# A change to a kernel

A Trainium2 kernel in raw Bass. Each change is traced through the code before it is run; then its result is given, and at the end why.

## The inputs

From the reference program:

~~~python
kernel_name = 'mk_gnn_ffn_d1_gnn_r32_2bf8f6'
~~~

The reference program's inputs, by name, type and shape:

~~~text
x: float32 [50000, 768]
src: int32 [25000]
dst: int32 [25000]
L0_gnn_W: float32 [64, 64]
L0_gnn_attn_l: float32 [1, 12, 64]
L0_gnn_attn_r: float32 [1, 12, 64]
L0_gnn_W_res: float32 [64, 64]
L0_ffn_moe0_W1: float32 [768, 96]
L0_ffn_moe0_b1: float32 [96]
L0_ffn_moe0_W2: float32 [96, 768]
L0_ffn_moe0_b2: float32 [768]
L0_ffn_A1_W: float32 [5, 768, 96]
L0_ffn_A1_b: float32 [5, 96]
L0_ffn_A2_W: float32 [5, 96, 768]
L0_ffn_A2_b: float32 [5, 768]
L0_ffn_G_W: float32 [6, 768, 2]
L0_ffn_mids: int32 [64]
~~~

## The kernel

This version passes the check below. Parts that the changes do not touch are left out, as marked.

~~~python
import numpy as np
import concourse.bass as bass
from concourse import mybir
from contextlib import ExitStack
N_NODES = 50000
N_EDGES = 25000
D = 768
HEADS = 12
DH = D // HEADS
HID = 96
NCLS = 6
NEXP = 5
P = 128
NC = D // P
HC = P // DH
PAIR = 2
U = 196
XR = 14
GR = 7
NT = -(-N_NODES // (P * U)) * U
NQ = NT // PAIR
NP = NT * P
G = 7
BODY = 2 * G
EC = -(-N_EDGES // (P * BODY)) * BODY
NG = EC // G
NB = EC // BODY
EP = EC * P
HG = G * HEADS
EH = EC // 2
FTW = P + HC
PAD_NODE = NP - 1
NO_ROW = 1 << 20
BIG = 1e30
EPS = 1e-5
N_MEMSETS = 10
SLOPE = 0.2
L_NORM = 8
L_TR = 9
L_FT = 10
L_MSG = 20
L_SUM = 21
L_AGG = 22
NBLK = 3
BLK = 4 * P
L_BASE = 3
L_RES = 4
L_Y = 5
L_SQ = 6
L_N2 = 9
L_T2 = 10
L_UP = 12
L_DOWN = 14
L_OUT = 15
L_XT = 3
L_ST = 20
GT0 = [[0, 1, 0, 0, 1, 0], [0, 1, 0, 0, 0, 1], [0, 0, 1, 0, 1, 0],
       [0, 0, 1, 0, 0, 1], [0, 0, 0, 1, 1, 0], [0, 0, 0, 1, 0, 1]]
PAIRS = [[(j - 1, k - 1) for j in range(1, 6) for k in range(1, 6) if j != k and g[j] and g[k]] for g in GT0]
def turns(eng, n, drain):
    yield 0
    yield 1
    if n > 2:
        with eng.Fori(2, n) as b:
            yield b
    for b in range(drain):
        yield n + b
def settle(eng):
    eng.nop(nofuse=True)
def exists(t, n):
    return not isinstance(t, int) or 0 <= t < n
def at_least(eng, sem, value):
    if not isinstance(value, int) or value > 0:
        eng.wait_ge(sem, value)
def gnn_ffn_kernel(nc, x, x_cols, edges, dst_next, dst_prev, dst_ends, chunk_base, sel_heads,
# ... lines 76 to 79 left out
    ALU = mybir.AluOpType
    ACT = mybir.ActivationFunctionType
    AX = mybir.AxisListType
    ds = bass.ds
    with ExitStack() as ctx:
        def sb(name, shape, dt=f32):
            return ctx.enter_context(nc.sbuf_tensor(name, shape, dt))
        def sem(name):
            return ctx.enter_context(nc.semaphore(name))
        agg_d = nc.dram_tensor("agg_scratch", [EP, D], f32).ap()
        tab_d = nc.dram_tensor("tab_scratch", [HG, NG, 4], f32).ap()
        row_d = nc.dram_tensor("row_scratch", [NP, 1], i32).ap()
        cls_d = nc.dram_tensor("cls_scratch", [NCLS, D], f32).ap()
        arena = sb("arena", [P, 42920])
        def part(lo, *shape, rows=P):
            size = 1
            for s in shape:
                size *= s
            flat = arena[0:rows, lo:lo + size]
            if len(shape) == 2:
                return flat.rearrange("p (a b) -> p a b", b=shape[1])
            if len(shape) == 3:
                return flat.rearrange("p (a b c) -> p a b c", b=shape[1], c=shape[2])
            return flat
# ... lines 104 to 106 left out
        mask_ring = part(32424, BODY, P)
        both_t = part(34216, 2, 2 * D)
        agg_ring = part(37544, G, D)
        x_ring = part(0, XR, D)
# ... lines 111 to 114 left out
        t2 = part(38400, 2, NC, PAIR * P)
        junk = part(35328, 2, D)
        cls_x = part(36864, PAIR, D, rows=NCLS // PAIR)
        a1_sb = part(0, NC, NEXP, HID)
        a2_sb = part(2880, NEXP, D, rows=HID + 1)
        co = part(6720, 3, D, rows=NCLS)
# ... lines 121 to 133 left out
        pens = part(34216, 2, EC, rows=HEADS)
        m_run = part(34608, EC + 1, rows=HEADS)
        t_run = part(34806, EC + 1, rows=HEADS)
        gap = part(35004, 4, EC, rows=HEADS)
        coef = part(35788, 4, EC, rows=HEADS)
        w2_sb = part(21504, D, rows=HID + 1)
        w_dup = part(22272, P, rows=DH)
# ... lines 141 to 145 left out
        ident = sb("ident", [P, P])
# ... lines 147 to 149 left out
        v_sb = sb("v_sb", [P, NC * (2 * HEADS + 2)])
# ... lines 151 to 153 left out
        w1_sb = sb("w1_sb", [P, NC, HID])
# ... lines 155 to 157 left out
        h_hi = sb("h_hi", [HID + 1, 2, PAIR * P], f32r)
# ... lines 159 to 164 left out
        dstbf = sb("dstbf", [P, EC])
        same_f = sb("same_f", [P, EC])
        dst_slot = sb("dst_slot", [P, 2, G])
        same_x = sb("same_x", [P, 2, HG])
# ... lines 169 to 189 left out
        bn1 = sb("bn1", [P, 2, 2, 6])
        mv1 = sb("mv1", [P, XR // PAIR, 3])
        s_st = sb("s_st", [P, XR // PAIR, PAIR])
        q_st = sb("q_st", [P, XR // PAIR, 3])
        ve_n = sb("ve_n", [P, XR // PAIR, 4])
# ... lines 195 to 203 left out
        ps = ctx.enter_context(nc.psum_tensor("ps", [P, 8, 512], f32))
        def sums(b, co):
            return sum2_ps if isinstance(b, int) and co > EC - L_SUM + L_FT and (EC - 1 - co) % 2 == 1 else sum_ps
        def twice(b, co):
            return 1 if isinstance(b, int) and co > EC - L_SUM + L_FT + 1 else 0
        def pair(n):
            return ps[:, 2 * n:2 * n + 2, :].rearrange("p a b -> p (a b)")[:, 0:D]
# ... lines 211 to 215 left out
        cnt_ps = ps[0:EH, 7, 2 * P:2 * P + 2]
        dst_ps, a2_ps = ps[:, 7, 2 * P:3 * P], ps[:, 7, 3 * P:3 * P + HEADS]
        l_const = sem("l_const")
        l_edges = sem("l_edges")
        s_memset = sem("s_memset")
# ... lines 221 to 228 left out
        s_cnt = sem("s_cnt")
# ... lines 230 to 243 left out
        s_dsl = sem("s_dsl")
        s_norm = sem("s_norm")
        s_tds = sem("s_tds")
# ... lines 247 to 252 left out
        s_mask = sem("s_mask")
        s_leak = sem("s_leak")
        s_ert = sem("s_ert")
# ... lines 256 to 269 left out
        s_sum = sem("s_sum")
        s_eo = sem("s_eo")
        d_agg = [sem(f"d_agg{u}") for u in range(G)]
# ... lines 273 to 291 left out
        d_x = [sem(f"d_x{u}") for u in range(XR // PAIR)]
# ... lines 293 to 295 left out
        s_bn1 = sem("s_bn1")
        s_ag1 = sem("s_ag1")
        s_sum1 = sem("s_sum1")
        s_sq1 = sem("s_sq1")
        s_ven = sem("s_ven")
        s_rn = sem("s_rn")
# ... lines 302 to 304 left out
        s_y = sem("s_y")
        s_sq2 = sem("s_sq2")
        s_n2 = sem("s_n2")
        s_tp2 = sem("s_tp2")
        s_te2 = sem("s_te2")
# ... lines 310 to 319 left out
        s_clst = sem("s_clst")
# ... lines 321 to 332 left out
        agg_v = agg_d.rearrange("(c p) d -> c p d", p=P)
        tail_v = agg_d.rearrange("(i c e) d -> c i e d", i=2, e=P)
        NCONST = 10
        VW = 2 * HEADS + 2
        OFF = 2 * HEADS
        block = ctx.enter_context(nc.Block())
        @block.sync
        def _(sp):
# ... lines 341 to 344 left out
            sp.dma_start(wgv[:, :, 0:P], w_gnn_bd[:, None, :].to_broadcast([P, NC, P])).then_inc(l_const, 16)
            sp.dma_start(wr_bd[:], w_res_bd).then_inc(l_const, 16)
            sp.dma_start(w1_sb[:], w1.rearrange("(c p) h -> p c h", p=P)).then_inc(l_const, 16)
            sp.dma_start(b1_sb[:], b1.rearrange("(p a) -> p a", a=1)).then_inc(l_const, 16)
            sp.dma_start(w2_sb[0:HID, :], w2).then_inc(l_const, 16)
            sp.dma_start(w2_sb[HID:HID + 1, :], b2.rearrange("(a c) -> a c", a=1)).then_inc(l_const, 16)
# ... lines 351 to 355 left out
            for b in turns(sp, NB, 2):
                for i in range(BODY):
                    co_ = BODY * b + i - L_AGG
                    if exists(co_, EC):
                        v = (i - L_AGG) % G
                        sp.wait_ge(s_eo, co_ + 1)
                        sp.dma_start(agg_v[ds(co_, 1)].rearrange("a p d -> p (a d)"), agg_ring[:, v, :])\
                            .then_inc(d_agg[v], 16)
# ... lines 364 to 373 left out
            for b in turns(sp, NT // U, 1):
                for u in range(U):
                    t = b * U + u
                    if u % PAIR == 0 and exists(t, NT):
# ... lines 378 to 381 left out
                        at_least(sp, s_y, t - XR + PAIR)
# ... lines 383 to 423 left out
        def _(pool):
# ... lines 425 to 470 left out
            for u in range(G):
                pool.wait_ge(d_agg[u], 16 * (EC // G))
# ... lines 473 to 486 left out
            for b in turns(pool, NT // U, 1):
                for u in range(U):
# ... lines 489 to 502 left out
                    if exists(ty, NT):
                        v = (u - L_N2) % XR
                        w = (v // PAIR + 4) % (XR // PAIR)
                        k = v % PAIR
                        pool.wait_ge(s_rn, b * (U // PAIR) + (u - L_N2) // PAIR + 4)
# ... lines 508 to 523 left out
                    if u % PAIR == 0 and exists(q - 1, NQ + 3):
# ... lines 525 to 529 left out
        def _(act):
# ... lines 531 to 571 left out
            act.wait_ge(s_gap, 1)
            nc.scalar.activation(gap, gap, ACT.Exp).then_inc(s_gexp, 1)
            for u in range(G):
                act.wait_ge(d_agg[u], 16 * (EC // G))
# ... lines 576 to 579 left out
            for b in turns(act, NT // U, 1):
                for u in range(U):
                    t = b * U + u
                    ts = t - 1
                    if u % PAIR == 0 and exists(ts, NT):
                        v = (u - 1) % XR
                        w = (v // PAIR + 1) % (XR // PAIR)
                        act.wait_ge(s_sum1, b * (U // PAIR) + (u - 1) // PAIR + 1)
                        nc.scalar.activation(junk[:, 0, :], x_ring[:, v, :], ACT.Square, bias=mv1[:, w, 2:3],
                                             scale=-1.0, accum_out=q_st[:, w, 0:1]).then_inc(s_sq1, 1)
                    tb_ = t - L_T2
                    if exists(tb_, NT):
# ... lines 592 to 594 left out
                        nc.scalar.activation(t2[:, v, :, k * P:(k + 1) * P], pair(0).rearrange("p (c n) -> p c n", c=NC),
                                             ACT.Copy).then_inc(s_te2, 1)
                        if isinstance(b, int) and tb_ < PAIR:
                            act.wait_ge(s_te2, tb_ + 1)
                            nc.scalar.activation(cls_t[:, :, tb_:NCLS:PAIR],
                                                 t2[:, v, :, k * P:k * P + NCLS // PAIR], ACT.Copy).then_inc(s_clst, 1)
                    tq = t - L_SQ
                    if exists(tq, NT):
                        v = (u - L_SQ) % XR
                        w = (v // PAIR + 4) % (XR // PAIR)
# ... lines 605 to 607 left out
                        nc.scalar.activation(junk[:, 1, :], y_ring[:, v, :], ACT.Square, bias=s_st[:, w, k:k + 1],
                                             scale=-float(D), accum_out=q_st[:, w, 1 + k:2 + k]).then_inc(s_sq2, 1)
                    th = b * (U // PAIR) + (u - L_UP - 1) // PAIR
                    if (u - L_UP) % PAIR == 1 and exists(th, NQ):
# ... lines 612 to 616 left out
                        at_least(act, s_down, PAIR * th - PAIR)
                        nc.scalar.activation(h_hi[0:HID, v, :], ps[0:HID, 6 + v, 0:PAIR * P], ACT.Copy).then_inc(s_hhi, 1)
                    if u % PAIR == 1 and exists(t, NT):
                        v = u % XR
                        w = (v // PAIR + 1) % (XR // PAIR)
                        act.wait_ge(d_x[v // PAIR], 32 * (U // XR * b + u // XR + 1))
                        at_least(act, s_sq1, b * (U // PAIR) + u // PAIR)
                        at_least(act, s_base, t - XR + 1)
                        nc.scalar.activation(junk[:, 0, :], x_ring[:, v, :], ACT.Copy, scale=1.0 / D,
                                             accum_out=mv1[:, w, 2:3])\
                            .then_inc(s_sum1, 1)
# ... lines 628 to 635 left out
        def _(pe):
# ... lines 637 to 647 left out
            def transposes(dst, src, done):
                for c in range(NC):
                    last = nc.tensor.transpose(dst[:, c * P:(c + 1) * P], src[:, c * P:(c + 1) * P], ident[:])
                last.then_inc(done, 1)
            for b in turns(pe, NB, 2):
                for i in range(BODY):
# ... lines 654 to 679 left out
                    if exists(ct, EC + 1):
                        at_least(pe, s_mask, ct)
# ... lines 682 to 687 left out
                    if exists(ct, EC):
                        v = (i - L_TR) % BODY
                        pe.wait_ge(s_dsl, 2 * b + (i - L_TR) // G + 1)
                        nc.tensor.transpose(dst_ps, dst_slot[:, v // G, v % G:v % G + 1].to_broadcast([P, P]), ident[:])\
                            .then_inc(s_tds, 1)
# ... lines 693 to 700 left out
                    if (i - 19) % G == 0 and exists(gw_, NG):
                        pe.wait_ge(s_exp, gw_ + 1)
                        pe.wait_ge(s_tot, gw_ + 1)
                        nc.tensor.transpose(w_ps, w_row[:], ident[0:HG, 0:HG])
                        nc.tensor.transpose(den_ps, m_row[:], ident[0:HG, 0:HG]).then_inc(s_wst, 1)
                    if exists(cf, EC):
                        v = (i - L_FT) % 2
# ... lines 708 to 713 left out
                    if exists(co_, EC):
# ... lines 715 to 721 left out
                        nc.tensor.matmul(to[:, 0:4 * P].rearrange("p (a f) -> p a f", f=P), mask_ring[:, v, :],
                                         ft_ring[:, v, 0:4, 0:P], start=True, stop=True)
                        nc.tensor.matmul(to[:, 4 * P:D].rearrange("p (a f) -> p a f", f=P), mask_ring[:, v, :],
                                         ft_ring[:, v, 4:NC, 0:P], start=True, stop=True).then_inc(s_sum, 1)
                    if isinstance(b, int) and c == EC + 14:
                        pe.wait_ge(s_eqf, 1)
# ... lines 728 to 756 left out
            for b in turns(pe, NT // U, 1):
                for u in range(U):
                    t = b * U + u
                    tt = t - L_T2
                    if exists(tt, NT):
                        pe.wait_ge(s_n2, tt + 1)
                        at_least(pe, s_te2, tt)
                        transposes(pair(0), n2[:, (u - L_T2) % 2, :], s_tp2)
                    tu = t - L_UP
                    if exists(tu, NT):
                        q = b * (U // PAIR) + (u - L_UP) // PAIR
                        v, k = (u - L_UP) // PAIR % 2, (u - L_UP) % PAIR
                        if k == 0:
                            pe.wait_ge(s_te2, tu + PAIR)
                            at_least(pe, s_hlo, q - 1)
                        for i in range(k * NC // PAIR, (k + 1) * NC // PAIR):
                            last = nc.tensor.matmul(ps[0:HID, 6 + v, 0:PAIR * P], w1_sb[:, i, :], t2[:, v, i, :],
                                                    start=(i == 0), stop=(i == NC - 1))
# ... lines 775 to 817 left out
        def _(dve):
            done = [0]
            def link_up(ins):
                done[0] += 1
                ins.then_inc(s_dve, 1)
                dve.wait_ge(s_dve, done[0])
            V = nc.vector
            V.memset(ones[:], 1.0).then_inc(s_memset, 1)
            V.memset(v_sb[:], 0.0).then_inc(s_memset, 1)
            V.memset(half[:], -0.5).then_inc(s_memset, 1)
            V.memset(h_hi[HID:HID + 1, :, :].bitcast(f32), 1.0).then_inc(s_memset, 1)
            V.memset(h_lo[HID:HID + 1, :, :].bitcast(f32), 0.0).then_inc(s_memset, 1)
# ... lines 830 to 865 left out
            V.tensor_tensor(w2_lo[:], w2_sb, w2_hi[:].bitcast(f32), ALU.subtract).then_inc(s_wgv, 1)
# ... lines 867 to 872 left out
            def per_head(a):
                return a.rearrange("p (n h) -> p n h", h=HC)
            for b in turns(dve, NB, 2):
                for i in range(BODY):
# ... lines 877 to 887 left out
                    gv = 2 * b + (i - 7) // G
# ... lines 889 to 894 left out
                    if k == 1 and exists(gn, NG):
# ... lines 896 to 900 left out
                        at_least(dve, s_ert, gn - 1)
                        V.tensor_copy(dst_slot[:, w, :], dstbf[:, ds(G * gn, G)])
                        V.tensor_copy(same_x[:, w, :].rearrange("p (g h) -> p g h", h=HEADS),
                                      same_f[:, ds(G * gn, G)][:, :, None].to_broadcast([P, G, HEADS])).then_inc(s_dsl, 1)
# ... lines 905 to 911 left out
                    if exists(ca, EC):
# ... lines 913 to 916 left out
                        at_least(dve, d_agg[j], 16 * (2 * b + (i - L_AGG) // G))
                        V.scalar_tensor_tensor(agg_ring[:, j, :].rearrange("p (c f) -> p c f", f=P),
# ... lines 919 to 971 left out
                    ct = c - L_TR
# ... lines 973 to 977 left out
                    if exists(ct, EC):
                        v = (i - L_TR) % BODY
                        w, j = v // G, v % G
                        dve.wait_ge(s_tds, ct + 1)
                        at_least(dve, s_sum, ct - BODY + 1)
                        V.tensor_scalar(mask_ring[:, v, :], dst_ps, dst_slot[:, w, j:j + 1], None,
# ... lines 984 to 1075 left out
            for b in turns(dve, NT // U, 1):
                for u in range(U):
# ... lines 1078 to 1087 left out
                    if exists(ty, NT):
# ... lines 1089 to 1091 left out
                        w4 = (v // PAIR + 4) % (XR // PAIR)
# ... lines 1093 to 1101 left out
                        V.scalar_tensor_tensor(y_ring[:, v, :], pair(1), 0.0, x_ring[:, v, :], ALU.max, ALU.add,
                                               accum_out=s_st[:, w4, k:k + 1]).then_inc(s_y, 1)
                    q = b * (U // PAIR) + u // PAIR
                    if u % PAIR == 0 and exists(q - 1, NQ + 3):
                        w = u // PAIR % (XR // PAIR)
                        if isinstance(q, int):
                            at_least(dve, s_ag1, min(q, NQ))
                            at_least(dve, s_sq1, min(q, NQ))
                            at_least(dve, s_sq2, PAIR * (q - 3))
                        else:
                            dve.wait_ge(s_ag1, q)
                            dve.wait_ge(s_sq1, q)
                            dve.wait_ge(s_sq2, PAIR * (q - 3))
                        V.tensor_scalar(ve_n[:, w, 0:1], mv1[:, w, 1:2], EPS, None, ALU.add)
                        V.tensor_scalar(ve_n[:, w, 1:2], q_st[:, w, 0:1], 1.0 / D, EPS, ALU.mult, ALU.add)
                        V.tensor_scalar(nm_n[:, w, :], s_st[:, w, :], -1.0 / D, None, ALU.mult)
                        V.tensor_scalar(ve_n[:, w, 2:4], q_st[:, w, 1:3], 1.0 / D ** 3, EPS, ALU.mult, ALU.add)\
                            .then_inc(s_ven, 1)
                    if u % PAIR == 0 and exists(t, NT):
                        v = u % XR
                        w = (v // PAIR + 1) % (XR // PAIR)
                        dve.wait_ge(d_x[v // PAIR], 32 * (U // XR * b + u // XR + 1))
                        for h in range(2):
                            V.bn_stats(bn1[:, u // PAIR % 2, h, :], x_ring[:, v, h * (D // 2):(h + 1) * (D // 2)]).then_inc(s_bn1, 1)
                    if u % PAIR == 0 and exists(t, NT):
                        v = u % XR
                        w = (v // PAIR + 1) % (XR // PAIR)
                        dve.wait_ge(s_bn1, 2 * (b * (U // PAIR) + u // PAIR + 1))
                        settle(dve)
                        V.bn_aggr(mv1[:, w, 0:2], bn1[:, u // PAIR % 2, :, :].rearrange("p a b -> p (a b)")).then_inc(s_ag1, 1)
# ... lines 1132 to 1167 left out
def kernel(x, src, dst, L0_gnn_W, L0_gnn_attn_l, L0_gnn_attn_r, L0_gnn_W_res, L0_ffn_moe0_W1, L0_ffn_moe0_b1,
# ... lines 1169 to 1172 left out
    def rows(a, n, fill):
        a = np.asarray(a)
        return np.concatenate([a, np.full((n - a.shape[0],) + a.shape[1:], fill, a.dtype)])
    def block_diagonal(w):
        out = np.zeros((P, P), w.dtype)
        for i in range(HC):
            out[i * DH:(i + 1) * DH, i * DH:(i + 1) * DH] = w.T
        return out
# ... lines 1181 to 1213 left out
    for name, a in arrays.items():
        a = np.ascontiguousarray(a)
        sent[f"in_{name}"] = a
        args.append(nc.dram_tensor(f"in_{name}", a.shape, mybir.dt.from_np(a.dtype), kind="ExternalInput").ap())
    args.append(nc.dram_tensor("out", (NP, D), mybir.dt.float32, kind="ExternalOutput").ap())
# ... lines 1219 to 1222 left out
~~~

## The check

Each version is built for the chip and then run in the instruction-level simulator with its race detector on. The run must end, and the outputs must be finite and agree with the reference within bounds. A version can fail by a data race, a semaphore race, a deadlock, NaN or inf, wrong values, a read of memory that it has not written, or a refusal by the build. The simulator fills memory that was never written with NaN and refuses most reads of bytes that still belong to an earlier tile.

## Change 1, to the kernel above

~~~diff
--- before.py
+++ after.py
@@ -35,23 +35,27 @@
 EPS = 1e-5
 N_MEMSETS = 10
 SLOPE = 0.2
+AR = 2
+LR = 6
+NL = 10
 L_NORM = 8
 L_TR = 9
 L_FT = 10
+L_DT = 20
 L_MSG = 20
 L_SUM = 21
 L_AGG = 22
 NBLK = 3
 BLK = 4 * P
 L_BASE = 3
-L_RES = 4
-L_Y = 5
-L_SQ = 6
-L_N2 = 9
-L_T2 = 10
-L_UP = 12
-L_DOWN = 14
-L_OUT = 15
+L_RES = 6
+L_Y = 7
+L_SQ = 8
+L_N2 = 11
+L_T2 = 12
+L_UP = 14
+L_DOWN = 16
+L_OUT = 17
 L_XT = 3
 L_ST = 20
 GT0 = [[0, 1, 0, 0, 1, 0], [0, 1, 0, 0, 0, 1], [0, 0, 1, 0, 1, 0],
@@ -90,7 +94,7 @@
         tab_d = nc.dram_tensor("tab_scratch", [HG, NG, 4], f32).ap()
         row_d = nc.dram_tensor("row_scratch", [NP, 1], i32).ap()
         cls_d = nc.dram_tensor("cls_scratch", [NCLS, D], f32).ap()
-        arena = sb("arena", [P, 42920])
+        arena = sb("arena", [P, 37288])
         def part(lo, *shape, rows=P):
             size = 1
             for s in shape:
@@ -104,17 +108,17 @@
         xs_ring = part(0, BODY, D)
         xd_ring = part(10752, BODY, D)
         ft_ring = part(21504, BODY, NC, FTW)
-        mask_ring = part(32424, BODY, P)
-        both_t = part(34216, 2, 2 * D)
-        agg_ring = part(37544, G, D)
+        mask_ring = part(32424, 2, P)
+        both_t = part(32680, 2, 2 * D)
+        agg_ring = part(35752, AR, D)
+        agg_last = part(6144, LR, D)
         x_ring = part(0, XR, D)
         xt_ring = part(10752, GR, D)
         g_ring = part(16128, GR, D)
         y_ring = part(21504, XR, D)
         n2 = part(32256, 2, D)
-        t2 = part(38400, 2, NC, PAIR * P)
         junk = part(35328, 2, D)
-        cls_x = part(36864, PAIR, D, rows=NCLS // PAIR)
+        cls_x = part(33792, PAIR, D, rows=NCLS // PAIR)
         a1_sb = part(0, NC, NEXP, HID)
         a2_sb = part(2880, NEXP, D, rows=HID + 1)
         co = part(6720, 3, D, rows=NCLS)
@@ -131,12 +135,14 @@
         o_last = part(22292, 2, D, rows=EH)
         o_first = part(23828, 2, D, rows=EH)
         fix_rows = part(25364, 2, D, rows=EH)
-        pens = part(34216, 2, EC, rows=HEADS)
-        m_run = part(34608, EC + 1, rows=HEADS)
-        t_run = part(34806, EC + 1, rows=HEADS)
-        gap = part(35004, 4, EC, rows=HEADS)
-        coef = part(35788, 4, EC, rows=HEADS)
+        pens = part(32680, 2, EC, rows=HEADS)
+        m_run = part(33072, EC + 1, rows=HEADS)
+        t_run = part(33270, EC + 1, rows=HEADS)
+        gap = part(33468, 4, EC, rows=HEADS)
+        coef = part(34252, 4, EC, rows=HEADS)
         w2_sb = part(21504, D, rows=HID + 1)
+        w1_sb = part(24000, NC, HID)
+        v_sb = part(24600, NC * (2 * HEADS + 2))
         w_dup = part(22272, P, rows=DH)
         dstp = part(22400, EC).bitcast(i32)
         dstn = part(22596, EC).bitcast(i32)
@@ -147,14 +153,16 @@
         wr_bd = sb("wr_bd", [P, P])
         wgv = sb("wgv", [P, NC, FTW])
         attn_sb = sb("attn_sb", [DH, 2 * HEADS])
-        v_sb = sb("v_sb", [P, NC * (2 * HEADS + 2)])
         v2c = sb("v2c", [P, NC, HEADS])
         ones = sb("ones", [P, P])
         sv = sb("sv", [P, 2 * HEADS])
-        w1_sb = sb("w1_sb", [P, NC, HID])
+        w1_hi = sb("w1_hi", [P, NC, HID], f32r)
+        w1_lo = sb("w1_lo", [P, NC, HID], f32r)
         b1_sb = sb("b1_sb", [HID, 1])
         w2_hi = sb("w2_hi", [HID + 1, D], f32r)
         w2_lo = sb("w2_lo", [HID + 1, D], f32r)
+        t2_hi = sb("t2_hi", [P, 2, NC, PAIR * P], f32r)
+        t2_lo = sb("t2_lo", [P, 2, NC, PAIR * P], f32r)
         h_hi = sb("h_hi", [HID + 1, 2, PAIR * P], f32r)
         h_lo = sb("h_lo", [HID + 1, 2, PAIR * P], f32r)
         csr = sb("csr", [P, P])
@@ -187,10 +195,9 @@
         idx_f = sb("idx_f", [EH, 2])
         idx_i = sb("idx_i", [EH, 2], i32)
         nrow = sb("nrow", [P, XR], i32)
-        bn1 = sb("bn1", [P, 2, 2, 6])
         mv1 = sb("mv1", [P, XR // PAIR, 3])
         s_st = sb("s_st", [P, XR // PAIR, PAIR])
-        q_st = sb("q_st", [P, XR // PAIR, 3])
+        q_st = sb("q_st", [P, XR // PAIR, 4])
         ve_n = sb("ve_n", [P, XR // PAIR, 4])
         r_n = sb("r_n", [P, XR // PAIR, 4])
         nm_n = sb("nm_n", [P, XR // PAIR, PAIR])
@@ -206,6 +213,10 @@
             return sum2_ps if isinstance(b, int) and co > EC - L_SUM + L_FT and (EC - 1 - co) % 2 == 1 else sum_ps
         def twice(b, co):
             return 1 if isinstance(b, int) and co > EC - L_SUM + L_FT + 1 else 0
+        def agg_row(b, co, v):
+            if isinstance(b, int) and co >= EC - NL:
+                return agg_last[:, (co - EC + NL) % LR, :]
+            return agg_ring[:, v % AR, :]
         def pair(n):
             return ps[:, 2 * n:2 * n + 2, :].rearrange("p a b -> p (a b)")[:, 0:D]
         ft_ps = ps[:, 3:5, 0:3 * FTW].rearrange("p a (b w) -> p a b w", w=FTW)
@@ -213,7 +224,7 @@
         sum2_ps = ps[:, 3:5, :].rearrange("p a b -> p (a b)")[:, 0:D]
         row_ps = ps[0:HG, 7, 0:2 * P]
         w_ps, den_ps = ps[:, 7, 0:HG], ps[:, 7, P:P + HG]
-        cnt_ps = ps[0:EH, 7, 2 * P:2 * P + 2]
+        cnt_ps = ps[0:EH, 7, 3 * P + 2 * HEADS:3 * P + 2 * HEADS + 2]
         dst_ps, a2_ps = ps[:, 7, 2 * P:3 * P], ps[:, 7, 3 * P:3 * P + HEADS]
         l_const = sem("l_const")
         l_edges = sem("l_edges")
@@ -269,7 +280,7 @@
         s_msg = sem("s_msg")
         s_sum = sem("s_sum")
         s_eo = sem("s_eo")
-        d_agg = [sem(f"d_agg{u}") for u in range(G)]
+        d_agg = [sem(f"d_agg{u}") for u in range(AR)]
         d_tab = sem("d_tab")
         l_tab = sem("l_tab")
         d_last = sem("d_last")
@@ -293,10 +304,8 @@
         d_out = [sem(f"d_out{u}") for u in range(XR // PAIR)]
         d_xt = [sem(f"d_xt{u}") for u in range(GR)]
         d_g = [sem(f"d_g{u}") for u in range(GR)]
-        s_bn1 = sem("s_bn1")
-        s_ag1 = sem("s_ag1")
-        s_sum1 = sem("s_sum1")
-        s_sq1 = sem("s_sq1")
+        s_st1 = sem("s_st1")
+        s_lo2 = sem("s_lo2")
         s_ven = sem("s_ven")
         s_rn = sem("s_rn")
         s_base = sem("s_base")
@@ -344,7 +353,7 @@
             sp.dma_start(attn_sb[:], attn).then_inc(l_const, 16)
             sp.dma_start(wgv[:, :, 0:P], w_gnn_bd[:, None, :].to_broadcast([P, NC, P])).then_inc(l_const, 16)
             sp.dma_start(wr_bd[:], w_res_bd).then_inc(l_const, 16)
-            sp.dma_start(w1_sb[:], w1.rearrange("(c p) h -> p c h", p=P)).then_inc(l_const, 16)
+            sp.dma_start(w1_sb, w1.rearrange("(c p) h -> p c h", p=P)).then_inc(l_const, 16)
             sp.dma_start(b1_sb[:], b1.rearrange("(p a) -> p a", a=1)).then_inc(l_const, 16)
             sp.dma_start(w2_sb[0:HID, :], w2).then_inc(l_const, 16)
             sp.dma_start(w2_sb[HID:HID + 1, :], b2.rearrange("(a c) -> a c", a=1)).then_inc(l_const, 16)
@@ -357,9 +366,9 @@
                 for i in range(BODY):
                     co_ = BODY * b + i - L_AGG
                     if exists(co_, EC):
-                        v = (i - L_AGG) % G
+                        v = (i - L_AGG) % AR
                         sp.wait_ge(s_eo, co_ + 1)
-                        sp.dma_start(agg_v[ds(co_, 1)].rearrange("a p d -> p (a d)"), agg_ring[:, v, :])\
+                        sp.dma_start(agg_v[ds(co_, 1)].rearrange("a p d -> p (a d)"), agg_row(b, co_, v))\
                             .then_inc(d_agg[v], 16)
                     if isinstance(b, int) and co_ == EC - 12:
                         sp.wait_ge(s_ecol, EC)
@@ -379,6 +388,9 @@
                         j = v // PAIR
                         n = U // XR * b + u // XR
                         q = b * (U // PAIR) + u // PAIR
+                        if isinstance(t, int) and t == XR - LR:
+                            for w in range(AR):
+                                sp.wait_ge(d_agg[w], 16 * (EC // AR))
                         at_least(sp, s_y, t - XR + PAIR)
                         settle(sp)
                         sp.dma_start(x_ring[:, v:v + PAIR, :], x_v[ds(q, 1)].rearrange("q p k c -> p (q k) c"))\
@@ -468,8 +480,8 @@
                         w = (i - 12) // G % 2
                         pool.tensor_tensor(r_a[:, w, 1:2 * G:2], ve_a[:, w, 1:2 * G:2], half[:, 0:G], ALU.pow)\
                             .then_inc(s_rpd, 1)
-            for u in range(G):
-                pool.wait_ge(d_agg[u], 16 * (EC // G))
+            for u in range(AR):
+                pool.wait_ge(d_agg[u], 16 * (EC // AR))
             pool.wait_ge(s_idx, 1)
             for n in range(2):
                 pool.indirect_dma_start(o_first[:, n, :], None, agg_d,
@@ -502,9 +514,9 @@
                     ty = t - L_N2
                     if exists(ty, NT):
                         v = (u - L_N2) % XR
-                        w = (v // PAIR + 4) % (XR // PAIR)
+                        w = (v // PAIR + 5) % (XR // PAIR)
                         k = v % PAIR
-                        pool.wait_ge(s_rn, b * (U // PAIR) + (u - L_N2) // PAIR + 4)
+                        pool.wait_ge(s_rn, b * (U // PAIR) + (u - L_N2) // PAIR + 5)
                         at_least(pool, s_tp2, ty - 1)
                         settle(pool)
                         pool.tensor_scalar(n2[:, v % 2, :], y_ring[:, v, :], nm_n[:, w, k:k + 1],
@@ -521,7 +533,7 @@
                                                 bass.IndirectOffsetOnAxis(nrow[:, v:v + 1], 0),
                                                 bounds_check=EP - 1, oob_is_err=False).then_inc(d_g[g], 16)
                     q = b * (U // PAIR) + u // PAIR
-                    if u % PAIR == 0 and exists(q - 1, NQ + 3):
+                    if u % PAIR == 0 and exists(q - 1, NQ + 4):
                         w = u // PAIR % (XR // PAIR)
                         pool.wait_ge(s_ven, q)
                         settle(pool)
@@ -571,8 +583,8 @@
                               tab_d[k * HEADS:(k + 1) * HEADS]).then_inc(l_tab, 16)
             act.wait_ge(s_gap, 1)
             nc.scalar.activation(gap, gap, ACT.Exp).then_inc(s_gexp, 1)
-            for u in range(G):
-                act.wait_ge(d_agg[u], 16 * (EC // G))
+            for u in range(AR):
+                act.wait_ge(d_agg[u], 16 * (EC // AR))
             act.dma_start(o_last, tail_v[:, :, P - 1, :]).then_inc(d_last, 16)
             act.wait_ge(s_keep, 1)
             nc.scalar.activation(keep_b.rearrange("p (a b) e -> p a b e", b=2),
@@ -581,32 +593,32 @@
                 for u in range(U):
                     t = b * U + u
                     ts = t - 1
-                    if u % PAIR == 0 and exists(ts, NT):
-                        v = (u - 1) % XR
+                    if exists(ts, NT):
+                        v, k = (u - 1) % XR, (u - 1) % PAIR
                         w = (v // PAIR + 1) % (XR // PAIR)
-                        act.wait_ge(s_sum1, b * (U // PAIR) + (u - 1) // PAIR + 1)
-                        nc.scalar.activation(junk[:, 0, :], x_ring[:, v, :], ACT.Square, bias=mv1[:, w, 2:3],
-                                             scale=-1.0, accum_out=q_st[:, w, 0:1]).then_inc(s_sq1, 1)
+                        act.wait_ge(s_st1, 2 * t - 1)
+                        nc.scalar.activation(junk[:, 0, :], x_ring[:, v, :], ACT.Square, bias=mv1[:, w, 2 * k:2 * k + 1],
+                                             scale=-1.0, accum_out=q_st[:, w, k:k + 1]).then_inc(s_st1, 1)
                     tb_ = t - L_T2
                     if exists(tb_, NT):
                         v, k = (u - L_T2) // PAIR % 2, (u - L_T2) % PAIR
                         act.wait_ge(s_tp2, tb_ + 1)
                         at_least(act, s_up, b * (U // PAIR) + (u - L_T2) // PAIR - 1)
-                        nc.scalar.activation(t2[:, v, :, k * P:(k + 1) * P], pair(0).rearrange("p (c n) -> p c n", c=NC),
-                                             ACT.Copy).then_inc(s_te2, 1)
                         if isinstance(b, int) and tb_ < PAIR:
-                            act.wait_ge(s_te2, tb_ + 1)
                             nc.scalar.activation(cls_t[:, :, tb_:NCLS:PAIR],
-                                                 t2[:, v, :, k * P:k * P + NCLS // PAIR], ACT.Copy).then_inc(s_clst, 1)
+                                                 pair(0).rearrange("p (c n) -> p c n", c=NC)[:, :, 0:NCLS // PAIR],
+                                                 ACT.Copy).then_inc(s_clst, 1)
+                        nc.scalar.activation(t2_hi[:, v, :, k * P:(k + 1) * P],
+                                             pair(0).rearrange("p (c n) -> p c n", c=NC), ACT.Copy).then_inc(s_te2, 1)
                     tq = t - L_SQ
                     if exists(tq, NT):
                         v = (u - L_SQ) % XR
-                        w = (v // PAIR + 4) % (XR // PAIR)
+                        w = (v // PAIR + 5) % (XR // PAIR)
                         k = v % PAIR
                         act.wait_ge(s_y, tq + 1)
                         at_least(act, s_sq2, tq)
                         nc.scalar.activation(junk[:, 1, :], y_ring[:, v, :], ACT.Square, bias=s_st[:, w, k:k + 1],
-                                             scale=-float(D), accum_out=q_st[:, w, 1 + k:2 + k]).then_inc(s_sq2, 1)
+                                             scale=-float(D), accum_out=q_st[:, w, 2 + k:3 + k]).then_inc(s_sq2, 1)
                     th = b * (U // PAIR) + (u - L_UP - 1) // PAIR
                     if (u - L_UP) % PAIR == 1 and exists(th, NQ):
                         v = (u - L_UP - 1) // PAIR % 2
@@ -616,15 +628,15 @@
                         act.wait_ge(s_h, th + 1)
                         at_least(act, s_down, PAIR * th - PAIR)
                         nc.scalar.activation(h_hi[0:HID, v, :], ps[0:HID, 6 + v, 0:PAIR * P], ACT.Copy).then_inc(s_hhi, 1)
-                    if u % PAIR == 1 and exists(t, NT):
-                        v = u % XR
+                    if exists(t, NT):
+                        v, k = u % XR, u % PAIR
                         w = (v // PAIR + 1) % (XR // PAIR)
                         act.wait_ge(d_x[v // PAIR], 32 * (U // XR * b + u // XR + 1))
-                        at_least(act, s_sq1, b * (U // PAIR) + u // PAIR)
+                        at_least(act, s_st1, 2 * t)
                         at_least(act, s_base, t - XR + 1)
                         nc.scalar.activation(junk[:, 0, :], x_ring[:, v, :], ACT.Copy, scale=1.0 / D,
-                                             accum_out=mv1[:, w, 2:3])\
-                            .then_inc(s_sum1, 1)
+                                             accum_out=mv1[:, w, 2 * k:2 * k + 1])\
+                            .then_inc(s_st1, 1)
             act.wait_ge(l_cls, 16 * 5)
             act.wait_ge(s_ch, 1)
             for a in range(NEXP):
@@ -677,19 +689,15 @@
                         last.then_inc(s_ft, 1)
                     gs_ = 2 * b + (i - 18) // G
                     ga = 2 * b + (i - 20) // G
-                    if exists(ct, EC + 1):
-                        at_least(pe, s_mask, ct)
+                    cd = c - L_DT
+                    if exists(cd, EC + 1):
+                        at_least(pe, s_mask, cd)
                     if exists(cf, EC + 1):
                         at_least(pe, s_ecol, cf)
                     if (i - 18) % G == 0 and exists(gs_, NG):
                         pe.wait_ge(s_same, gs_ + 1)
                     if (i - 20) % G == 0 and exists(ga, NG):
                         pe.wait_ge(s_alpha, ga + 1)
-                    if exists(ct, EC):
-                        v = (i - L_TR) % BODY
-                        pe.wait_ge(s_dsl, 2 * b + (i - L_TR) // G + 1)
-                        nc.tensor.transpose(dst_ps, dst_slot[:, v // G, v % G:v % G + 1].to_broadcast([P, P]), ident[:])\
-                            .then_inc(s_tds, 1)
                     gt_ = 2 * b + (i - 17) // G
                     if (i - 17) % G == 0 and exists(gt_, NG):
                         w = (i - 17) // G % 2
@@ -703,6 +711,11 @@
                         pe.wait_ge(s_tot, gw_ + 1)
                         nc.tensor.transpose(w_ps, w_row[:], ident[0:HG, 0:HG])
                         nc.tensor.transpose(den_ps, m_row[:], ident[0:HG, 0:HG]).then_inc(s_wst, 1)
+                    if exists(cd, EC):
+                        v = (i - L_DT) % BODY
+                        pe.wait_ge(s_dsl, 2 * b + (i - L_DT) // G + 1)
+                        nc.tensor.transpose(dst_ps, dst_slot[:, v // G, v % G:v % G + 1].to_broadcast([P, P]), ident[:])\
+                            .then_inc(s_tds, 1)
                     if exists(cf, EC):
                         v = (i - L_FT) % 2
                         pe.wait_ge(s_etr, NBLK * cf + NBLK)
@@ -719,9 +732,9 @@
                         if isinstance(b, int) and co_ == EC - L_SUM + L_FT + 1:
                             pe.wait_ge(s_eft, EC)
                         to = sums(b, co_)
-                        nc.tensor.matmul(to[:, 0:4 * P].rearrange("p (a f) -> p a f", f=P), mask_ring[:, v, :],
+                        nc.tensor.matmul(to[:, 0:4 * P].rearrange("p (a f) -> p a f", f=P), mask_ring[:, v % 2, :],
                                          ft_ring[:, v, 0:4, 0:P], start=True, stop=True)
-                        nc.tensor.matmul(to[:, 4 * P:D].rearrange("p (a f) -> p a f", f=P), mask_ring[:, v, :],
+                        nc.tensor.matmul(to[:, 4 * P:D].rearrange("p (a f) -> p a f", f=P), mask_ring[:, v % 2, :],
                                          ft_ring[:, v, 4:NC, 0:P], start=True, stop=True).then_inc(s_sum, 1)
                     if isinstance(b, int) and c == EC + 14:
                         pe.wait_ge(s_eqf, 1)
@@ -760,18 +773,19 @@
                     tt = t - L_T2
                     if exists(tt, NT):
                         pe.wait_ge(s_n2, tt + 1)
-                        at_least(pe, s_te2, tt)
+                        at_least(pe, s_lo2, tt)
                         transposes(pair(0), n2[:, (u - L_T2) % 2, :], s_tp2)
                     tu = t - L_UP
                     if exists(tu, NT):
                         q = b * (U // PAIR) + (u - L_UP) // PAIR
                         v, k = (u - L_UP) // PAIR % 2, (u - L_UP) % PAIR
                         if k == 0:
-                            pe.wait_ge(s_te2, tu + PAIR)
+                            pe.wait_ge(s_lo2, tu + PAIR)
                             at_least(pe, s_hlo, q - 1)
                         for i in range(k * NC // PAIR, (k + 1) * NC // PAIR):
-                            last = nc.tensor.matmul(ps[0:HID, 6 + v, 0:PAIR * P], w1_sb[:, i, :], t2[:, v, i, :],
-                                                    start=(i == 0), stop=(i == NC - 1))
+                            for n, (w, h) in enumerate(((w1_hi, t2_hi[:, v]), (w1_lo, t2_hi[:, v]), (w1_hi, t2_lo[:, v]))):
+                                last = nc.tensor.matmul(ps[0:HID, 6 + v, 0:PAIR * P], w[:, i, :], h[:, i, :],
+                                                        start=(i == 0 and n == 0), stop=(i == NC - 1 and n == 2))
                         if k == PAIR - 1:
                             last.then_inc(s_up, 1)
                     td = t - L_DOWN
@@ -823,7 +837,7 @@
                 dve.wait_ge(s_dve, done[0])
             V = nc.vector
             V.memset(ones[:], 1.0).then_inc(s_memset, 1)
-            V.memset(v_sb[:], 0.0).then_inc(s_memset, 1)
+            V.memset(v_sb, 0.0).then_inc(s_memset, 1)
             V.memset(half[:], -0.5).then_inc(s_memset, 1)
             V.memset(h_hi[HID:HID + 1, :, :].bitcast(f32), 1.0).then_inc(s_memset, 1)
             V.memset(h_lo[HID:HID + 1, :, :].bitcast(f32), 0.0).then_inc(s_memset, 1)
@@ -863,6 +877,8 @@
             dve.wait_ge(s_v, 5)
             V.tensor_copy(wgv[:, :, P:FTW], v26[:, :, 0:HC]).then_inc(s_wgv, 1)
             link_up(V.tensor_copy(w2_hi[:], w2_sb))
+            link_up(V.tensor_copy(w1_hi[:], w1_sb))
+            V.tensor_tensor(w1_lo[:], w1_sb, w1_hi[:].bitcast(f32), ALU.subtract)
             V.tensor_tensor(w2_lo[:], w2_sb, w2_hi[:].bitcast(f32), ALU.subtract).then_inc(s_wgv, 1)
             dve.wait_ge(s_csr, 1)
             V.tensor_copy(csr[:], ps[:, 2, 0:P])
@@ -885,6 +901,14 @@
                             dve.wait_ge(d_ge[G - 1], 32)
                         V.tensor_copy(e_slot[:, q % 2, :, :].rearrange("p a b -> p (a b)"),
                                       e_all[:, ds(G * ge, G), :].rearrange("p a b -> p (a b)")).then_inc(s_es, 1)
+                    gc = 2 * b + (i - 15) // G
+                    if k == 1 and exists(gc, NG):
+                        w = (i - 15) // G % 2
+                        at_least(dve, s_ert, gc - 1)
+                        at_least(dve, s_tds, G * (gc - 1))
+                        V.tensor_copy(dst_slot[:, w, :], dstbf[:, ds(G * gc, G)])
+                        V.tensor_copy(same_x[:, w, :].rearrange("p (g h) -> p g h", h=HEADS),
+                                      same_f[:, ds(G * gc, G)][:, :, None].to_broadcast([P, G, HEADS])).then_inc(s_dsl, 1)
                     gv = 2 * b + (i - 7) // G
                     if k == 0 and exists(gv, NG):
                         w = (i - 7) // G % 2
@@ -898,10 +922,6 @@
                         at_least(dve, s_norm, G * (gn - 1))
                         V.scalar_tensor_tensor(nm_a[:, w, :], mvs[:, w, :, 0], -1.0, r_a[:, w, 0:2 * G:2],
                                                ALU.mult, ALU.mult).then_inc(s_nm, 1)
-                        at_least(dve, s_ert, gn - 1)
-                        V.tensor_copy(dst_slot[:, w, :], dstbf[:, ds(G * gn, G)])
-                        V.tensor_copy(same_x[:, w, :].rearrange("p (g h) -> p g h", h=HEADS),
-                                      same_f[:, ds(G * gn, G)][:, :, None].to_broadcast([P, G, HEADS])).then_inc(s_dsl, 1)
                     gd = 2 * b + (i - 9) // G
                     if k == 2 and exists(gd, NG):
                         w = (i - 9) // G % 2
@@ -914,8 +934,11 @@
                         w, j = v // G, v % G
                         dve.wait_ge(s_sum, ca + 1)
                         dve.wait_ge(s_nmd, 2 * b + (i - L_AGG) // G + 1)
-                        at_least(dve, d_agg[j], 16 * (2 * b + (i - L_AGG) // G))
-                        V.scalar_tensor_tensor(agg_ring[:, j, :].rearrange("p (c f) -> p c f", f=P),
+                        if not isinstance(b, int) or ca < EC - NL:
+                            at_least(dve, d_agg[v % AR], 16 * (BODY // AR * b + (i - L_AGG) // AR))
+                        elif ca >= EC - NL + LR:
+                            dve.wait_ge(d_agg[v % AR], 16 * ((ca - LR) // AR + 1))
+                        V.scalar_tensor_tensor(agg_row(b, ca, v).rearrange("p (c f) -> p c f", f=P),
                                                csr[:, None, :].to_broadcast([P, NC, P]), nmd_b[:, w, j:j + 1],
                                                sums(b, ca).rearrange("p (c f) -> p c f", f=P), ALU.mult, ALU.add)\
                             .then_inc(s_eo, 1)
@@ -969,18 +992,18 @@
                             settle(dve)
                             V.bn_aggr(mvs[:, w, j, 2 * side:2 * side + 2],
                                       bn_a[:, i % 2, side, :, :].rearrange("p a b -> p (a b)")).then_inc(s_ag, 1)
-                    ct = c - L_TR
                     cf = c - L_FT
                     gm = 2 * b + (i - 17) // G
                     ga = 2 * b + (i - 19) // G
                     if exists(cf, EC):
                         dve.wait_ge(s_sc, cf + 1)
-                    if exists(ct, EC):
-                        v = (i - L_TR) % BODY
+                    cd = c - L_DT
+                    if exists(cd, EC):
+                        v = (i - L_DT) % BODY
                         w, j = v // G, v % G
-                        dve.wait_ge(s_tds, ct + 1)
-                        at_least(dve, s_sum, ct - BODY + 1)
-                        V.tensor_scalar(mask_ring[:, v, :], dst_ps, dst_slot[:, w, j:j + 1], None,
+                        dve.wait_ge(s_tds, cd + 1)
+                        at_least(dve, s_sum, cd - 1)
+                        V.tensor_scalar(mask_ring[:, v % 2, :], dst_ps, dst_slot[:, w, j:j + 1], None,
                                         ALU.is_equal).then_inc(s_mask, 1)
                     if (i - 17) % G == 0 and exists(gm, NG):
                         dve.wait_ge(s_ert, gm + 1)
@@ -1089,7 +1112,7 @@
                         v = (u - L_Y) % XR
                         g = (u - L_Y) % GR
                         w = (v // PAIR + 1) % (XR // PAIR)
-                        w4 = (v // PAIR + 4) % (XR // PAIR)
+                        w5 = (v // PAIR + 5) % (XR // PAIR)
                         k = v % PAIR
                         dve.wait_ge(s_res, ty + 1)
                         dve.wait_ge(s_rn, b * (U // PAIR) + (u - L_Y) // PAIR + 1)
@@ -1100,35 +1123,27 @@
                         if v % PAIR == 0:
                             at_least(dve, d_out[v // PAIR], 16 * (U // XR * b + (u - L_Y) // XR))
                         V.scalar_tensor_tensor(y_ring[:, v, :], pair(1), 0.0, x_ring[:, v, :], ALU.max, ALU.add,
-                                               accum_out=s_st[:, w4, k:k + 1]).then_inc(s_y, 1)
+                                               accum_out=s_st[:, w5, k:k + 1]).then_inc(s_y, 1)
+                    tl = t - L_T2
+                    if exists(tl, NT):
+                        v, k = (u - L_T2) // PAIR % 2, (u - L_T2) % PAIR
+                        f = slice(k * P, (k + 1) * P)
+                        dve.wait_ge(s_te2, tl + 1)
+                        V.tensor_tensor(t2_lo[:, v, :, f], pair(0).rearrange("p (c n) -> p c n", c=NC),
+                                        t2_hi[:, v, :, f].bitcast(f32), ALU.subtract).then_inc(s_lo2, 1)
                     q = b * (U // PAIR) + u // PAIR
-                    if u % PAIR == 0 and exists(q - 1, NQ + 3):
+                    if u % PAIR == 0 and exists(q - 1, NQ + 4):
                         w = u // PAIR % (XR // PAIR)
                         if isinstance(q, int):
-                            at_least(dve, s_ag1, min(q, NQ))
-                            at_least(dve, s_sq1, min(q, NQ))
-                            at_least(dve, s_sq2, PAIR * (q - 3))
+                            at_least(dve, s_st1, 4 * min(q, NQ))
+                            at_least(dve, s_sq2, PAIR * (q - 4))
                         else:
-                            dve.wait_ge(s_ag1, q)
-                            dve.wait_ge(s_sq1, q)
-                            dve.wait_ge(s_sq2, PAIR * (q - 3))
-                        V.tensor_scalar(ve_n[:, w, 0:1], mv1[:, w, 1:2], EPS, None, ALU.add)
-                        V.tensor_scalar(ve_n[:, w, 1:2], q_st[:, w, 0:1], 1.0 / D, EPS, ALU.mult, ALU.add)
+                            dve.wait_ge(s_st1, 4 * q)
+                            dve.wait_ge(s_sq2, PAIR * (q - 4))
+                        V.tensor_scalar(ve_n[:, w, 0:2], q_st[:, w, 0:2], 1.0 / D, EPS, ALU.mult, ALU.add)
                         V.tensor_scalar(nm_n[:, w, :], s_st[:, w, :], -1.0 / D, None, ALU.mult)
-                        V.tensor_scalar(ve_n[:, w, 2:4], q_st[:, w, 1:3], 1.0 / D ** 3, EPS, ALU.mult, ALU.add)\
+                        V.tensor_scalar(ve_n[:, w, 2:4], q_st[:, w, 2:4], 1.0 / D ** 3, EPS, ALU.mult, ALU.add)\
                             .then_inc(s_ven, 1)
-                    if u % PAIR == 0 and exists(t, NT):
-                        v = u % XR
-                        w = (v // PAIR + 1) % (XR // PAIR)
-                        dve.wait_ge(d_x[v // PAIR], 32 * (U // XR * b + u // XR + 1))
-                        for h in range(2):
-                            V.bn_stats(bn1[:, u // PAIR % 2, h, :], x_ring[:, v, h * (D // 2):(h + 1) * (D // 2)]).then_inc(s_bn1, 1)
-                    if u % PAIR == 0 and exists(t, NT):
-                        v = u % XR
-                        w = (v // PAIR + 1) % (XR // PAIR)
-                        dve.wait_ge(s_bn1, 2 * (b * (U // PAIR) + u // PAIR + 1))
-                        settle(dve)
-                        V.bn_aggr(mv1[:, w, 0:2], bn1[:, u // PAIR % 2, :, :].rearrange("p a b -> p (a b)")).then_inc(s_ag1, 1)
                     th = b * (U // PAIR) + (u - L_UP - 1) // PAIR
                     if (u - L_UP) % PAIR == 1 and exists(th, NQ):
                         v = (u - L_UP - 1) // PAIR % 2
~~~

### Trace

1. The hunks, in order.
   - Constants: `AR=2`, `LR=6`, `NL=10`, `L_DT=20`; `L_RES` to `L_OUT` each grow by 2.
   - Arena 42920 -> 37288. `mask_ring` has 2 slots, `agg_ring` 2 slots, `agg_last` 6 slots at 6144, and `t2` goes. `cls_x`, `pens`..`coef`, `w1_sb` and `v_sb` move.
   - New f32r tensors `w1_hi/lo` and `t2_hi/lo`; `bn1` goes; `q_st` has 4 columns.
   - `agg_row` is new, `cnt_ps` moves to columns 408:410 of bank 7, `d_agg` has 2 semaphores, and `s_st1`, `s_lo2` replace four others.
   - Sync, Pool and ACT: `d_agg` waits, `w` +5, `NQ + 4`, statistics for both tiles on ACT.
   - PE: the `dst_ps` transpose moves to `L_DT`; the up matmul is split in three.
   - DVE: `dst_slot` is copied at `gc`, `agg_row` is used, masks run at `cd`, `t2_lo` is formed, bn statistics go.

2. Arena layout. `mask_ring` 32424+256=32680; `both_t` +3072=35752; `agg_ring` +1536=37288, the exact end. `coef` 34252+784=35036 stays inside the old `both_t` range. `n2` ends at 33792, `cls_x` at 35328, `junk` at 36864. `junk` now overlaps `agg_ring`; ACT waits `d_agg[u]` for `16 * (EC // AR)` = 1568 on both semaphores before its node loop, and that is the full total of 98 stores each. Closed. The SBUF total grows by 915 floats per partition and cannot be formed, as tensor lines are left out.

3. `w1_sb` (24000..24576) and `v_sb` (24600..24756) sit in `ft_ring` slots 3 and 4. Can slot 3 be overwritten before `w1_lo` is formed? `w1_lo` stands before the `w2_lo` line with `.then_inc(s_wgv, 1)`, and `w2_sb` already shares slot 0 under that signal. The exact PE wait is left out. The parts between `dstn` and `ident` are left out too.

4. Node statistics. ACT at t=0: sum, `s_st1`=1. At t=1: square waits 1, gives 2; sum waits 2, gives 3. At t=2: square waits 3, gives 4. DVE at q=1 waits 4; the last, q=196, waits 784. `mv1` columns 0 and 2 fit its 3 columns, and `q_st` uses 0:2 and 2:4 of 4. Pair p's y is at steps 2p+7 and 2p+8, its squares at 2p+8 and 2p+9, and q=p+5 at 2p+10 waits `s_sq2` >= 2(p+1); `n2` at 2p+11 waits `s_rn` >= p+5. The last pair, p=195, needs q=200, and `exists(q - 1, NQ + 4)` admits 199. Counts agree.

5. Split of t2. ACT copies hi from banks 0 and 1, DVE waits `s_te2, tl + 1` before reading the same banks, and PE waits `s_lo2, tt` before rewriting them. The cls copy precedes `s_te2` on ACT. `t2_lo` has one PSUM input, legal for VectorE. Slot reuse is covered through ACT's `s_up` wait, ahead of `s_te2`. PE at k=0 waits `s_lo2, tu + PAIR`, made at step tu+13 against use at tu+14. The accumulation starts once and stops once per group. No cycle shows in the printed lines: PE step t needs DVE step t-1, which needs PE step t-1.

6. Masks. For chunk co at step co+21, `at_least(pe, s_mask, cd)` has cd=co+1, so the mask is complete. DVE waits `s_sum` >= cd-1 before reusing the slot of cd-2. For cd=195 the step is 215, and the PE wait at 216 has cd=196, inside `exists(cd, EC + 1)`. The dst slot copy at step 7g+15 waits `s_tds` >= 7(g-1), covering group g-2. Does PE read `same_x` at 7g+17 before any `s_dsl` wait? The top wait asks `s_ecol` >= 7g+7. If DVE makes that signal it comes from step 7g+16, after the copy; its line is left out.

7. Bank 7. With cf present, DVE waits `s_sc, cf + 1` before the mask read, so PE's writes of the step are over. After c=205 cf is gone. At 206 and 208 the dst transpose is after the row and w transposes, so `s_tds` covers them. At c=EC+14=210 PE transposes chunk 190 into bank 7, and `cnt_ps`, also in bank 7, is filled after `pe.wait_ge(s_eqf, 1)`. Formerly the last mask was made at 205; now masks run to 215. Can the cnt matmul meet DVE's read of `dst_ps`? The new columns are disjoint, but the Trainium skill's PSUM page counts a collision by bank and quadrant, not by column. What raises `s_eqf` and when `cnt_ps` is read are left out, so this stays a possible bank conflict.

8. `agg_ring` in the steady part. DVE for chunk ca waits `d_agg[v % AR]` >= 16*(7b+(i-22)//2) = 16*(ca//2). For ca=24 that is 192, the twelve stores 0,2,..,22, and no later even store can be issued before this write. Every increment is needed, so the wait is exact.

9. `agg_last`. It covers `xs_ring` slots 8..13, which hold chunks 190..195 in the last body. Chunk 186 is written at step 208 after `s_sum` >= 187, and PE's last transposes of those slots are at about step 205, earlier in its order. The x load of slot 8 waits 1568 on both semaphores at `t == XR - LR`. The memory reuse closes there.

10. The waits for `agg_last`. For ca=186..191 neither branch waits: `ca < EC - NL` is false for ca >= 186, and `ca >= EC - NL + LR` begins at 192. Sync waits only `s_eo, co_ + 1` before each store. So the stores of chunks 184, 186, 188 and 190 can all be in flight, all with `.then_inc(d_agg[0], 16)`; 185, 187, 189 and 191 likewise on `d_agg[1]`.

11. Then ca=192 waits `d_agg[0]` >= 16*((192-6)//2+1) = 16*94 = 1504. That is meant as chunks 0,2,..,186. Can other increments meet it? Stores 188 and 190 add up to 32 more. With 186 at 10 of its 16, the +6 can come from 188. The Trainium skill's DMA page says this of two DMAs in flight on one semaphore: engines finish independently, the later DMA's early engine completions fill the count, and it advises one semaphore per in-flight slot. It also says completion is not FIFO per issuing engine.

12. Does anything else order store 186 before DVE's write of slot 0 for chunk 192? `s_sum` and `s_nmd` carry no store completion, and the sync queue waits for no store between 186 and 190. Before the change, seven semaphores served seven slots, each waited on before its slot was rewritten. The wait at 192 can therefore pass while slot 0 is still being read by the store; 193..195 repeat it.

13. Weighing. The steady ring, masks, statistics and the t2 split close in the printed lines. Two faults remain: the ambiguous intermediate waits on `d_agg` at ca=192..195, fully visible, and the possible bank 7 collision at step 210, resting on lines left out. The semaphore fault does not depend on unseen lines and is ranked first, though a checker that treats stores of one queue as ordered would let it through. The forecast is a semaphore race on `d_agg`, with a bank conflict as the next candidate.

Verdict before the run: it fails with a semaphore race (chance of passing: 36 in 100).

### Result

The version failed with a data race.

~~~text
PsumBankConflict: PSUM bank conflict (core 0): DVE READ(ps) and the earlier PE WRITE(ps) both use PSUM bank 7, partitions 0-31, and nothing orders them: the earlier instruction is PE instruction #5397 and engine DVE is only synchronized with PE instructions through #5393.
Prior Instruction I-18731 :  PE Matmult out=[dt.float32@ps_set+3993:[[4096, 98], [1, 1]]] in=[dt.float32@ones_set:[[128, 128], [1, 1]], dt.float32@arena_set+17010:[[37288, 128], [1, 98]]] start_tensor_calc=True stop_tensor_calc=True tile_size=(128, 128) tile_position=(0, 0)  update:S[s_cnt]++1
Current Instruction I-33694 : DVE TensorScalarPtr wait:S[s_sum]>=189 out=[dt.float32@arena_set+32424:[[37288, 128], [1, 128]]] in=[dt.float32@ps_set+3840:[[4096, 128], [1, 128]], dt.float32@dst_slot_set+8:[[14, 128], [1, 1]]] op0=AluOpType.is_equal reverse0=False op1=AluOpType.bypass reverse1=False apply_transpose=False is_tensor_scalar_addr=False is_scalar_tensor_tensor=False is_tensor_tensor_scan=False negate_second_output=False  update:S[s_mask]++1
~~~

## Trying a fix

Step 7 found it: `s_cnt` matmul #5397 wrote bank 7 beside chunk 190's mask read, synchronized through #5393. Bank 2, likely idle since `s_etr`, also separates the counts' later read from transposes 191..195. Steps 10 to 12's `d_agg` mixing is mended by ordering the last stores.

~~~diff
--- before.py
+++ after.py
@@ -225,5 +225,5 @@
         row_ps = ps[0:HG, 7, 0:2 * P]
         w_ps, den_ps = ps[:, 7, 0:HG], ps[:, 7, P:P + HG]
-        cnt_ps = ps[0:EH, 7, 3 * P + 2 * HEADS:3 * P + 2 * HEADS + 2]
+        cnt_ps = ps[0:EH, 2, 0:2]
         dst_ps, a2_ps = ps[:, 7, 2 * P:3 * P], ps[:, 7, 3 * P:3 * P + HEADS]
         l_const = sem("l_const")
@@ -369,4 +369,6 @@
                         v = (i - L_AGG) % AR
                         sp.wait_ge(s_eo, co_ + 1)
+                        if isinstance(b, int) and co_ >= EC - NL:
+                            sp.wait_ge(d_agg[v], 16 * (co_ // AR))
                         sp.dma_start(agg_v[ds(co_, 1)].rearrange("a p d -> p (a d)"), agg_row(b, co_, v))\
                             .then_inc(d_agg[v], 16)
~~~

The counts leave the bank that masks use until step 215. The new sync wait admits store 188 only after 186 has landed, so 1504 at chunk 192 has one meaning; 193..195 follow alike. It waits on earlier stores only, hence no cycle. Memory does not grow. The main risk is an unprinted use of bank 2 before the counts are read, or a further fault in the node phase. Chance of passing: 62 in 100.

The patched version passed the check.

The run confirms that the patched version passes; it was not run on a chip. The bank change cures the conflict. That bank 2 is free of other uses guesses at left-out lines. The sync waits cure the `d_agg` mixing by giving up overlap among the last stores of one semaphore. Those for chunks 188..191 suffice; 186, 187 and 192..195 add more order than needed. No run tested either hunk alone.

## Why change 1 failed

The Trainium skill's PSUM page sets the rule: two engines on one bank and quadrant collide even at disjoint columns. Before the change the last mask was at step 204, and PE's `at_least(pe, s_mask, ct)` with `ct` = 196 at step 205 put the count matmuls after it. `L_DT = 20` removed that protection. A chip would be harmed whenever the two overlap in time: error 1004 and wrong data.

The trace in hindsight. Step 7 found the exact place, but closed it as "a possible bank conflict" because "What raises `s_eqf` and when `cnt_ps` is read are left out". The printed lines already showed PE's only printed mask wait at step 210 to ask for a count of 190, which covers the masks up to chunk 189, and DVE's transpose wait for chunk 190 met before the count matmuls. A late `s_eqf` only delays PE, and orders nothing against DVE's mask unless it follows that mask; the message shows that no such order held. Its "made at 205" is also off: 195+9 = 204, with the covering PE wait at 205.

Step 13 then ranked the `d_agg` waits first. They begin at chunk 192, step 214, after step 210, so the failing run did not reach them. The ambiguity is real: increments of 188 and 190 were ordered neither after the wait at 192 nor after all the increments it counted. In the patched version sync waits for 1504 before store 188 and for 1520 before store 190, so the uncounted increments come after the counted ones. The odd chunks go alike.

To carry over. When a change delays the reads of a PSUM region, list every access by another engine, read or write, to the same bank and quadrant in the new step range, and check for each that a wait orders it against the read; disjoint columns do not help. To forecast which of two faults a run reports, compare the steps at which they are met.
